# A change to a kernel

A Trainium2 kernel in Tile. Each change is traced through the code before it is run; then its result is given, and at the end why.

## The inputs

From the reference program:

~~~python
kernel_name = 'mk_gnn_preln_d4_gnn_r8_325fd7'
~~~

The reference program's inputs, by name, type and shape:

~~~text
x: float32 [1024, 512]
src: int32 [17408]
dst: int32 [17408]
edge_attr_4: float32 [17408, 4]
edge_attr_8: float32 [17408, 8]
edge_type_8: int32 [17408]
edge_weight: float32 [17408]
L0_gnn_weight: float32 [512, 512]
L0_gnn_bias: float32 [512]
L1_gnn_W_up0: float32 [128, 128]
L1_gnn_W_up1: float32 [128, 128]
L1_gnn_W_mlp1: float32 [8, 64]
L1_gnn_W_mlp2: float32 [64, 64]
L1_gnn_W_mlp3: float32 [64, 64]
L1_gnn_W_mlp4: float32 [64, 512]
L1_gnn_W_out0: float32 [256, 128]
L1_gnn_W_out1: float32 [256, 128]
L2_gnn_W1_0: float32 [512, 512]
L2_gnn_W1_1: float32 [512, 512]
L2_gnn_b1: float32 [512]
L2_gnn_gamma: float32 [512]
L2_gnn_beta: float32 [512]
L2_gnn_W2_0: float32 [512, 512]
L2_gnn_W2_1: float32 [512, 512]
L2_gnn_b2: float32 [512]
L3_gnn_basis0: float32 [4, 512, 512]
L3_gnn_comp0: float32 [8, 4]
L3_gnn_bias0: float32 [512]
L3_gnn_loop0: float32 [512, 512]
L3_gnn_basis1: float32 [4, 512, 512]
L3_gnn_comp1: float32 [8, 4]
L3_gnn_bias1: float32 [512]
L3_gnn_loop1: float32 [512, 512]
~~~

## The kernel

This version passes the check below. Parts that the changes do not touch are left out, as marked.

~~~python
import math
from contextlib import nullcontext
import concourse.bass as bass
import concourse.tile as tile
from concourse import mybir
from concourse.masks import make_identity
from concourse._compat import with_exitstack
F32 = mybir.dt.float32
F16 = mybir.dt.float16
BF16 = mybir.dt.bfloat16
I32 = mybir.dt.int32
AF = mybir.ActivationFunctionType
ALU = mybir.AluOpType
AX = mybir.AxisListType
DVE = mybir.EngineType.DVE
P = 128
N = 1024
NB = N // P
D = 512
KC = D // P
E = 17408
ET = E // P
MUL = 128
HID = 64
RB = 8
NREL = 8
NBAS = 4
SILU_2MOM = 1.679177
EPS = 1e-5
G = 2
NG = ET // G
W = 32
NY = 5
NQ = E // 1024
# ... lines 35 to 37 left out
def gnn_stack(ctx, tc, a, out, xtab, htabs, hidtab):
    nc = tc.nc
    PSUM = bass.MemoryType.PSUM
    psum = ctx.enter_context(tc.tile_pool(name="psum", bufs=4, space=PSUM))
    const = ctx.enter_context(tc.tile_pool(name="const", bufs=1))
    wpool = ctx.enter_context(tc.tile_pool(name="wpool", bufs=4))
    small = ctx.enter_context(tc.tile_pool(name="small", bufs=2))
    work = ctx.enter_context(tc.tile_pool(name="work", bufs=3))
    stage = const.tile([P, NB, D], F32, name="stage")
    setup_cm = tc.tile_pool(name="setup", bufs=1)
    setup = setup_cm.__enter__()
    def bank(name):
        return psum.tile([P, 512], F32, tag="bank", name=name)
    def bank2(name):
        return psum.tile([P, 2, 512], F32, tag="bank2", name=name, bufs=2)
    def row_bcast(ap, n):
        return bass.AP(tensor=ap.tensor, offset=ap.offset, ap=[[0, P], [1, n]])
    dg_i = setup.tile([NG, G * P], I32, name="dg_i")
# ... lines 56 to 67 stand in the diff
        return w
    def bias_row(name, key):
# ... lines 70 to 80 stand in the diff
    w_up0 = const.tile([P, MUL], F32, name="w_up0")
    w_up1 = const.tile([P, MUL], F32, name="w_up1")
    w_out0 = const.tile([P, 2, MUL], F32, name="w_out0")
# ... lines 84 to 95 stand in the diff
    ident16 = const.tile([P, P], F16, name="ident16")
    nc.gpsimd.tensor_copy(ident16, ident)
    one16 = const.tile([P, 1], F16, name="one16")
    nc.gpsimd.memset(one16, 1.0)
    iota = const.tile([P, N], F16, name="iota")
# ... lines 101 to 106 stand in the diff
    nc.gpsimd.memset(eps, EPS)
    settle = setup.tile([NG, NB - 1], F32, name="settle")
    nc.gpsimd.iota(settle, pattern=[[-17, NB - 1]], base=-21, channel_multiplier=2, allow_small_or_imprecise_dtypes=True)
    nc.vector.tensor_scalar(settle, settle, 0.0, float(P), op0=ALU.is_ge, op1=ALU.mult)
    floor = setup.tile([NG, 1], F32, name="floor")
    nc.vector.reduce_sum(floor, settle, axis=AX.X)
    dg_f = setup.tile([NG, G * P], F32, name="dg_f")
    nc.vector.tensor_copy(dg_f, dg_i)
    ext = setup.tile([NG, 2], F32, name="ext")
    nc.vector.tensor_reduce(ext[:, 0:1], dg_f, axis=AX.X, op=ALU.min)
    nc.vector.tensor_reduce(ext[:, 1:2], dg_f, axis=AX.X, op=ALU.max)
    nc.vector.tensor_scalar_min(ext[:, 0:1], ext[:, 0:1], float(N - W))
    nc.vector.tensor_scalar(ext[:, 1:2], ext[:, 1:2], ext[:, 0:1], float(W - 1), op0=ALU.subtract, op1=ALU.subtract)
    nc.vector.tensor_sub(floor, floor, ext[:, 0:1])
    nc.vector.tensor_max(ext[:, 1:2], ext[:, 1:2], floor)
    spread = setup.tile([NG, 2, NG], F32, name="spread")
    for j in range(2):
        nc.vector.tensor_scalar(spread[:, j, :], ident[:NG, :NG], ext[:, j : j + 1], None, op0=ALU.mult)
    pe = bank("p_ext")
    nc.tensor.matmul(pe[:, : 2 * NG], ones, spread.rearrange("g j h -> g (j h)"), start=True, stop=True)
    base_f = const.tile([P, NG], F32, name="base_f")
    nc.vector.tensor_copy(base_f, pe[:, :NG])
    base_i = const.tile([1, NG], I32, name="base_i")
    nc.vector.tensor_copy(base_i, pe[:1, :NG])
    S = 2048 // (G * P) - 1
    off = setup.tile([P, 3 * NG - 1 - S], F32, name="off")
    nc.vector.tensor_copy(off[:, :NG], pe[:, NG : 2 * NG])
    nc.vector.tensor_sub(off[:, NG : 2 * NG - 1], base_f[:, : NG - 1], base_f[:, 1:])
    nc.vector.scalar_tensor_tensor(off[:, 2 * NG - 1 :], base_f[:, : NG - S], float(W), base_f[:, S:], op0=ALU.add, op1=ALU.subtract)
    far = setup.tile([P, 1], F32, name="far")
    nc.vector.reduce_max(far, off, axis=AX.X)
    wide = const.tile([P, 1], I32, name="wide")
    flagged = nc.vector.tensor_scalar(wide, far, 0.5, None, op0=ALU.is_gt).ins
    general = nc.values_load(wide[0:1, 0:1], min_val=0, max_val=1,
                             skip_runtime_bounds_check_because="a comparison's result is 0 or 1")
# ... lines 142 to 154 stand in the diff
        nc.vector.tensor_scalar(nm, mv[:, 0:1], rs, -1.0, op0=ALU.mult, op1=ALU.mult)
        return rs, nm
    def norm_relu(h, xn, name):
        rs, nm = stats(xn, name)
        nc.scalar.activation(h, xn, AF.Relu, bias=nm, scale=rs)
    def whole(t, c):
        return t[:, c * P : (c + 1) * P]
    def normed(n, name):
# ... lines 163 to 175 stand in the diff
            nc.tensor.matmul(pz, hT[:, c, :], w[:, c, :], start=(c == 0), stop=(c == KC - 1))
        return pz
    def lagged(*stages):
        for n in range(NB + max(lag for _, lag in stages)):
            for stage, lag in stages:
                if 0 <= n - lag < NB:
                    stage(n - lag)
# ... lines 183 to 185 left out
                for j, z in enumerate(zs):
                    nc.tensor.matmul(pu, m[:, s, d * P : (d + 1) * P], z[:, s, :],
                                     start=(s == 0 and j == 0), stop=(s == NB - 1 and j == len(zs) - 1))
        return pus[0]
# ... lines 190 to 196 stand in the diff
    def gather(g, table, idx, t):
        nc.gpsimd.indirect_dma_start(
            out=g, out_offset=None, in_=table,
            in_offset=bass.IndirectOffsetOnAxis(ap=idx[:, t : t + 1], axis=0))
# ... lines 201 to 207 stand in the diff
    def dense0(n):
        nc.scalar.copy(zs0[:, n, :], dense(hT0[n], w_l0, f"pz0_{n}"))
    lagged((normed0, 0), (turned0, 2), (dense0, 3))
    setup_cm.__exit__(None, None, None)
    def stack(fast):
        src_f = const.tile([P, ET], F32, tag="src_f", name=f"src_f{fast}")
        dst_f = const.tile([P, ET], F32, tag="dst_f", name=f"dst_f{fast}")
        nc.vector.tensor_copy(dst_f, dst_i)
        if fast:
            nc.vector.tensor_tensor(
                dst_f.rearrange("p (g k) -> p g k", k=G), dst_f.rearrange("p (g k) -> p g k", k=G),
                base_f.unsqueeze(2).to_broadcast([P, NG, G]), op=ALU.subtract)
            ohw = const.tile([P, ET, W], F16, name="ohw")
        else:
            nc.vector.tensor_copy(src_f, src_i)
        def onehot(pool, f, t, dtype, tag, name):
            oh = pool.tile([P, N], dtype, tag=tag, name=name)
            nc.vector.tensor_scalar(oh, iota, f[:, t : t + 1], None, op0=ALU.is_equal)
            return oh
        cpool_cm = tc.tile_pool(name=f"cpool{fast}", bufs=1)
        cpool = cpool_cm.__enter__()
        cnt = cpool.tile([P, NB, N], F16 if fast else F32, name="cnt")
        l0_cm = tc.tile_pool(name=f"l0{fast}", bufs=1)
        l0 = l0_cm.__enter__()
        if fast:
            zero = cnt.rearrange("p i d -> p (i d)").bitcast(F32)
            nc.vector.memset(zero[:, : NB * N // 4], 0.0)
            nc.gpsimd.memset(zero[:, NB * N // 4 :], 0.0)
        feats = l0.tile([P, 3, 512], F32, name="feats")
# ... lines 237 to 246 stand in the diff
                                            (w_mlp2, SILU_2MOM / math.sqrt(HID)),
                                            (w_mlp3, SILU_2MOM / math.sqrt(HID)))):
# ... lines 249 to 255 stand in the diff
        NOW = 13 if fast else NQ
        layers = (step for q in range(NOW) for step in hidden(q))
        with tc.tile_pool(name=f"ohs{fast}", bufs=3 if fast else 4) as ohs:
            if fast:
                def place(op, by, name):
                    i = ohs.tile([P, ET], I32, name=f"{name}_i", bufs=1)
                    nc.vector.tensor_scalar(i, src_i, by, None, op0=op)
                    return i
                row = ohs.tile([P, ET], F16, name="row", bufs=1)
                nc.vector.tensor_copy(row, place(ALU.bitwise_and, P - 1, "low"))
                col_f = ohs.tile([P, ET], F32, name="col_f", bufs=1)
                nc.vector.tensor_copy(col_f, place(ALU.logical_shift_right, P.bit_length() - 1, "high"))
# ... lines 268 to 279 stand in the diff
                    if g * G % T == 0:
                        ro, co = nxt
                        j = g * G // T + 1
                        if j < ET // T:
                            nxt = places(row, P, j, "ro"), places(col, NB * W, j, "co")
# ... lines 285 to 298 stand in the diff
                B = 2
                for g in range(ET // B):
                    ts = range(g * B, (g + 1) * B)
                    so = [onehot(ohs, src_f, t, F16, "so", f"so_{t}") for t in ts]
                    do = [onehot(ohs, dst_f, t, F16, "do", f"do_{t}") for t in ts]
                    for i in range(NB):
                        for j in range(2):
                            ps = bank(f"pc_{g}_{i}_{j}")
                            for k in range(B):
                                nc.tensor.matmul(ps, so[k][:, i * P : (i + 1) * P], do[k][:, j * 512 : (j + 1) * 512],
                                                 start=(k == 0), stop=(k == B - 1))
                            part = cnt[:, i, j * 512 : (j + 1) * 512]
                            if g == 0:
# ... lines 312 to 317 stand in the diff
        if fast:
            for i in range(NB):
                for j in range(2):
                    pt = bank(f"pa_{i}_{j}")
                    part = slice(j * 512, (j + 1) * 512)
                    nc.tensor.matmul(pt, ident16, cnt[:, i, part], start=True, stop=False)
                    for q in range(4):
                        nc.tensor.matmul(pt[:, q * P : (q + 1) * P], cnt[:, 4 * j + q, i * P : (i + 1) * P], ident16,
                                         start=False, stop=(q == 3))
                    if j == 0:
                        nc.vector.tensor_scalar(adj[:, i, part], pt, 0.0, None, op0=ALU.is_gt)
                    else:
                        nc.scalar.activation(adj[:, i, part], pt, AF.Sign)
                diag = adj[:, i, i * P : (i + 1) * P]
                nc.vector.tensor_add(diag, diag, ident16)
            deg = bank("pdeg")[:, :NB]
            for d in range(NB):
                for s in range(NB):
                    nc.tensor.matmul(deg[:, d : d + 1], adj[:, s, d * P : (d + 1) * P], one16, start=(s == 0), stop=(s == NB - 1))
        else:
            deg = small.tile([P, NB], F32, tag="deg", name="deg0")
            for i in range(NB):
                for j in range(2):
                    pt = bank(f"pa_{i}_{j}")
                    for q in range(4):
                        nc.tensor.transpose(pt[:, q * P : (q + 1) * P], cnt[:, 4 * j + q, i * P : (i + 1) * P], ident)
                    part = adj[:, i, j * 512 : (j + 1) * 512]
                    nc.vector.tensor_add(part, pt, cnt[:, i, j * 512 : (j + 1) * 512])
                nc.vector.tensor_scalar(adj[:, i, :], adj[:, i, :], 0.0, None, op0=ALU.is_gt)
                diag = adj[:, i, i * P : (i + 1) * P]
                nc.vector.tensor_add(diag, diag, ident)
                nc.vector.reduce_sum(deg[:, i : i + 1], adj[:, i, :], axis=AX.X)
        sq = small.tile([P, NB], F32, tag="sq", name="sq0")
        nc.scalar.activation(sq, deg, AF.Sqrt)
# ... lines 352 to 357 stand in the diff
        else:
# ... lines 359 to 369 stand in the diff
            h1[d] = normed(d, "l1")
        def turned1(n):
            hT1[n] = transposed(h1[n], f"l1_{n}", lambda t, c: t[:, :MUL] if c == 0 else t[:, MUL + c - 1 :: 3])
        def up1(n):
            pu = bank(f"pup_{n}")
            for c in range(KC):
                nc.tensor.matmul(pu[:, c * P : (c + 1) * P], hT1[n][:, c, :], w_up0 if c == 0 else w_up1, start=True, stop=True)
            up = l0b.tile([P, D], F32, tag="up", name=f"up_{n}", bufs=2)
            nc.scalar.mul(up, pu, 1.0 / math.sqrt(MUL))
            nc.sync.dma_start(xtab[n * P : (n + 1) * P, :], up)
        half = NB // 2
        pus = [b[:, j, :] for b in (bank2("pu0_0"), bank2("pu0_2")) for j in range(2)]
        propagate(adj, terms, range(half), pus)
        for d in range(half):
            update0(d, pus[d])
        for d in range(half, NB):
            update0(d, propagate(adj, terms, [d], [bank(f"pu0_{d}")]))
            turn, up = (((0,), ()), ((1, 2), (0,)), ((3, 4), (1, 2)), ((5,), (3, 4)))[d - half]
            for n in up:
                up1(n)
# ... lines 390 to 392 left out
        order = [late[q + k] for q in range(0, len(late), 2) for _ in range(3) for k in range(2) if q + k < len(late)]
        def fill(n):
            for _ in range(n):
                if order:
# ... lines 397 to 411 stand in the diff
        l1 = l1_cm.__enter__()
        acc = l1.tile([P, 8, N], F32, tag="acc", name="acc1", bufs=1)
        if fast:
# ... lines 415 to 430 stand in the diff
                    nc.tensor.matmul(pw[:, k, :], hq[q][:, (t % 4) * P : (t % 4 + 1) * P], w_mlp4[:, t // 4 % 2, :],
                                     start=True, stop=True)
                w = pw.rearrange("p k (j u) -> p k j u", u=MUL)
                s0 = s[:, :, :MUL]
                s1 = s[:, :, MUL:].rearrange("p k (m u) -> p k m u", m=3)
                msg = l1e.tile([P, G, 6, MUL], F32, tag="msg", name=f"msg_{g}")
                dot = l1e.tile([P, G, 3, MUL], F32, tag="dot", name=f"dot_{g}", bufs=2 if fast else 1)
                for k in range(G):
                    for m in range(3):
                        nc.scalar.activation(dot[:, k, m, :], s1[:, k, m, :], AF.Copy, scale=ea[:, g * G + k, 1 + m : 2 + m])
                nc.vector.tensor_mul(msg[:, :, 0:2, :], w[:, :, 0:2, :], s0.unsqueeze(2).to_broadcast([P, G, 2, MUL]))
                nc.vector.tensor_mul(msg[:, :, 2:5, :], s1, w[:, :, 2:3, :].to_broadcast([P, G, 3, MUL]))
# ... lines 443 to 452 left out
            if fast:
                def weighted(g):
                    yo = l1e.tile([P, G, NY, W], F32, tag="yo", name=f"yo_{g}")
                    ts = slice(g * G, (g + 1) * G)
                    for k in range(G):
                        t = g * G + k
                        nc.gpsimd.tensor_mul(yo[:, k], ohw[:, t, :].unsqueeze(1).to_broadcast([P, NY, W]),
# ... lines 460 to 465 stand in the diff
                        nxt = message(g + 1), weighted(g + 1)
                    ps = bank(f"pg_{g}")[:, : 8 * W].rearrange("p (b w) -> p b w", w=W)
                    prods = [list(blocks(msg[:, k], lambda y, n, k=k: yo[:, k, y : y + n, :])) for k in range(G)]
                    for i in range(len(prods[0])):
                        for k in range(G):
# ... lines 471 to 478 stand in the diff
                    for j in range(2):
                        for y, bl in ((0, ((0, 0), (2, 5), (3, 6), (4, 7))), (1, ((1, 2),)), (2, ((1, 3),)), (3, ((1, 4),)), (4, ((5, 1),))):
                            yo = l1e.tile([P, G, 512], F32, tag="yo", name=f"yo_{g}_{j}_{y}")
                            for k in range(G):
                                t = g * G + k
                                nc.vector.tensor_scalar(yo[:, k, :], iota[:, j * 512 : (j + 1) * 512], dst_f[:, t : t + 1],
                                                        ea[:, t, y : y + 1], op0=ALU.is_equal, op1=ALU.mult)
                            for c, b in bl:
                                ps = bank(f"pg_{g}_{j}_{b}")
                                for k in range(G):
                                    nc.tensor.matmul(ps, msg[:, k, c, :], yo[:, k, :], start=(k == 0), stop=(k == G - 1))
                                part = acc[:, b, j * 512 : (j + 1) * 512]
                                if first:
# ... lines 492 to 503 stand in the diff
        sq = small.tile([P, NB], F32, tag="sq", name="sq2")
        nc.scalar.activation(sq, deg, AF.Sqrt)
        dinv = small.tile([P, NB], F32, tag="dinv", name="dinv2")
        nc.vector.reciprocal(dinv, sq)
        nc.vector.tensor_mul(dinv, dinv, has)
        ndinv = small.tile([P, NB], F32, tag="ndinv", name="ndinv2")
        nc.vector.tensor_scalar(ndinv, dinv, -1.0, None, op0=ALU.mult)
        with tc.tile_pool(name=f"l2{fast}", bufs=1) as l2:
            if fast:
                parts = l2.tile([P, 3, NB, D], BF16, tag="parts1", name="parts1")
                terms1 = [parts[:, j] for j in range(3)]
            else:
                terms1 = [l2.tile([P, NB, D], F32, tag="parts1", name="zs2")]
            y = stage
            h2 = {}
            scale = SILU_2MOM / math.sqrt(HID) / (math.sqrt(2 * MUL) * 10.0)
# ... lines 520 to 523 left out
            def out1(n):
                po = bank(f"po_{n}")
                ns = slice(n * P, (n + 1) * P)
                for c in range(KC):
                    w = w_out0 if c == 0 else w_out1
                    bl = (0, 1) if c == 0 else (1 + c, 4 + c)
                    for k, b in enumerate(bl):
                        nc.tensor.matmul(po[:, c * P : (c + 1) * P], acc[:, b, ns], w[:, k, :], start=(k == 0), stop=(k == 1))
                nc.vector.scalar_tensor_tensor(x[:, n, :MUL], po[:, :MUL], scale, x[:, n, :MUL], op0=ALU.mult, op1=ALU.add)
                xm = x[:, n, MUL:].rearrange("p (u m) -> p m u", m=3)
                nc.vector.scalar_tensor_tensor(xm, po[:, MUL:].rearrange("p (m u) -> p m u", m=3), scale, xm, op0=ALU.mult, op1=ALU.add)
                h2[n] = normed(n, "l2")
            hT2 = {}
            def turned2(n):
                hT2[n] = transposed(h2[n], f"c1_{n}")
            def dense1(n):
                hT = hT2[n]
                pz = dense(hT, w_l2[1], f"pz1_{n}")
                if fast:
                    split(l2, terms1, n, pz, dinv[:, n : n + 1], f"1_{n}")
                else:
# ... lines 545 to 551 stand in the diff
            else:
                terms2 = [l1.tile([P, NB, D], F32, tag="acc", name="zs3", bufs=1)]
            def prop1(d):
                pu = propagate(cnt, terms1, [d], [bank(f"pu1_{d}")])
                yd = y[:, d, :]
                nc.vector.scalar_tensor_tensor(yd, pu, ndinv[:, d : d + 1], yd, op0=ALU.mult, op1=ALU.add)
                rs, nm = stats(yd, f"c1_{d}")
                nc.scalar.activation(yd, yd, AF.Identity, bias=nm, scale=rs)
                nc.vector.tensor_mul(yd, yd, gamma)
                nc.vector.tensor_add(yd, yd, beta)
                nc.vector.scalar_tensor_tensor(yd, yd, 0.01, yd, op0=ALU.mult, op1=ALU.max)
                nc.gpsimd.tensor_add(x[:, d, :], x[:, d, :], b2)
            def turned3(n):
                hT2[n] = transposed(y[:, n, :], f"c2_{n}")
            def dense2(n):
                hT = hT2[n]
                pz = dense(hT, w_l2[3], f"pz2_{n}")
                if fast:
                    split(l2, terms2, n, pz, dinv[:, n : n + 1], f"2_{n}")
                else:
# ... lines 572 to 588 stand in the diff
                    ws.append(load_w(a[f"L3_gnn_basis{l}"][b], f"basis{l}_{b}{fast}"))
                return ws, bias_row(f"L3_gnn_bias{l}", f"l3_{l}{fast}")
            w3, brow = weights(0)
            hb = stage
            h3, hT3 = {}, {}
            def prop2(d):
                pu = propagate(cnt, terms2, [d], [bank(f"pu2_{d}")])
                nc.vector.scalar_tensor_tensor(x[:, d, :], pu, ndinv[:, d : d + 1], x[:, d, :], op0=ALU.mult, op1=ALU.add)
# ... lines 597 to 606 stand in the diff
            sums = l3.tile([P, KC, NBAS, N], F32, name="sums")
            if fast:
                nc.vector.memset(sums[:, 0], 0.0)
                nc.vector.memset(sums[:, 1, 0:2], 0.0)
                nc.scalar.activation(sums[:, 2], nil.to_broadcast([P, NBAS * N]).rearrange("p (b d) -> p b d", b=NBAS), AF.Copy)
                nc.scalar.activation(sums[:, 1, 2:4], nil.to_broadcast([P, 2 * N]).rearrange("p (b d) -> p b d", b=2), AF.Copy)
                nc.gpsimd.memset(sums[:, 3], 0.0)
            def ready(l, n, po):
                if l == 0:
                    nc.vector.tensor_add(hb[:, n, :], hb[:, n, :], po)
                    nc.scalar.activation(hb[:, n, :], hb[:, n, :], AF.Relu)
                    nc.sync.dma_start(htabs[1][n * P : (n + 1) * P, :], hb[:, n, :])
# ... lines 619 to 623 left out
            def products(l, n, w3):
                po = bank2(f"po3_{l}_{n}")[:, 0, :]
                for b in range(NBAS):
                    for c in range(KC):
                        nc.tensor.matmul(po, sums[:, c, b, n * P : (n + 1) * P], w3[1 + b][:, c, :],
                                         start=(b == 0 and c == 0), stop=(b == NBAS - 1 and c == KC - 1))
                        if b == NBAS - 1 and c == KC - 1:
                            ready(l, n, po)
                        yield
            for l in range(2):
                if l == 1:
                    w3, brow = weights(l)
                w = l3.tile([P, KC, D], F32, tag="w4", name=f"basis{l}_{NBAS - 1}{fast}")
                nc.sync.dma_start(w, a[f"L3_gnn_basis{l}"][NBAS - 1].rearrange("(c p) o -> p c o", p=P))
                w3.append(w)
                with tc.tile_pool(name=f"l3e{l}{fast}", bufs=3 if fast else 1, reuse_waits="tile") as l3e:
                    def turned5(n):
                        hT3[n] = transposed(hb[:, n, :], f"l3_1_{n}")
                    def loop1(n):
                        nc.vector.tensor_add(x[:, n, :], x[:, n, :], dense(hT3[n], w3[0], f"pl_1_{n}"))
# ... lines 644 to 655 stand in the diff
                        def weighted(g):
                            wo = l3e.tile([P, G, NBAS, W], F32, tag="wo", name=f"wo_{l}_{g}")
                            ts = slice(g * G, (g + 1) * G)
                            nc.vector.tensor_mul(wo, ohw[:, ts, :].unsqueeze(2).to_broadcast([P, G, NBAS, W]),
                                                 cw[:, l, ts, :].unsqueeze(3).to_broadcast([P, G, NBAS, W]))
                            return wo
                        todo = (step for n in range(NB) for step in products(l, n, w3))
                        given = 0
                        nxt = gathered(0), weighted(0)
                        for g in range(NG):
                            m, wo = nxt
                            if g + 1 < NG:
                                nxt = gathered(g + 1), weighted(g + 1)
                            ps = bank(f"ps_{l}_{g}")
                            for c in range(KC):
# ... lines 671 to 676 stand in the diff
                                    next(todo)
                                    given += 1
                            part = sums.rearrange("p c b d -> p (c b) d")[:, :, bass.ds(base(g), W)]
                            nc.vector.tensor_add(part, part, ps.rearrange("p (i w) -> p i w", w=W))
                        for _ in todo:
                            pass
                    else:
                        for g in range(NG):
                            m = gathered(g)
                            for b in range(NBAS):
                                for j in range(2):
                                    wo = l3e.tile([P, G, 512], F32, tag="wo", name=f"wo_{l}_{g}_{b}_{j}")
                                    for k in range(G):
                                        t = g * G + k
                                        nc.vector.tensor_scalar(wo[:, k, :], iota[:, j * 512 : (j + 1) * 512], dst_f[:, t : t + 1],
                                                                cw[:, l, t, b : b + 1], op0=ALU.is_equal, op1=ALU.mult)
                                    for c in range(KC):
                                        ps = bank(f"ps_{l}_{g}_{b}_{j}_{c}")
# ... lines 695 to 697 left out
                                        part = sums[:, c, b, j * 512 : (j + 1) * 512]
# ... lines 699 to 702 left out
                        for n in range(NB):
                            for _ in products(l, n, w3):
# ... lines 705 to 709 left out
def kernel(**inputs):
    import numpy as np
# ... lines 712 to 715 left out
    def put(name, v):
        v = np.ascontiguousarray(v)
        arrays[f"in_{name}_dram"] = v
        aps[name] = nc.dram_tensor(f"in_{name}_dram", v.shape, mybir.dt.from_np(v.dtype), kind="ExternalInput").ap()
    for name, v in inputs.items():
# ... lines 721 to 733 stand in the diff
            for j in range(P // (2 * RB)):
                for i in range(2):
                    f[(2 * j + i) * RB : (2 * j + i + 1) * RB, j, i * HID : (i + 1) * HID] = v
            v = f
        elif name in ("L1_gnn_W_mlp2", "L1_gnn_W_mlp3"):
            f = np.zeros((P, P), v.dtype)
# ... lines 740 to 742 left out
        elif name == "L1_gnn_W_mlp4":
            f = np.zeros((P, 2, 4 * MUL), v.dtype)
# ... lines 745 to 748 left out
    out = nc.dram_tensor("out_0_dram", (N, D), F32, kind="ExternalOutput").ap()
    xtab = nc.dram_tensor("xtab_dram", (N, D), F32, kind="Internal").ap()
    htabs = [nc.dram_tensor(f"htab{l}_dram", (N, D), F32, kind="Internal").ap() for l in range(2)]
    hidtab = nc.dram_tensor("hidtab_dram", (NQ * P, 512), F32, kind="Internal").ap()
# ... lines 753 to 756 left out
~~~

## The check

Each version is built for the chip and then run in the instruction-level simulator with its race detector on. The run must end, and the outputs must be finite and agree with the reference within bounds. A version can fail by a data race, a semaphore race, a deadlock, NaN or inf, wrong values, a read of memory that it has not written, or a refusal by the build. The simulator fills memory that was never written with NaN and refuses most reads of bytes that still belong to an earlier tile. Tile gives a tile its slot at its first write; tiles of one tag take their slots in the order in which the code first writes them, while other ready work may be reordered; a deadlock over slots is found when the kernel is built.

## Change 1, to the kernel above

~~~diff
--- before.py
+++ after.py
@@ -56,12 +56,11 @@
     nc.sync.dma_start(dg_i, a["dst_groups"])
     src_i = const.tile([P, ET], I32, name="src_i")
     dst_i = const.tile([P, ET], I32, name="dst_i")
-    nc.scalar.dma_start(dst_i, a["dst"])
-    nc.sync.dma_start(src_i, a["src"])
     x = const.tile([P, NB, D], F32, name="x")
     xv = a["x"].rearrange("(n p) d -> p n d", p=P)
-    for n in range(0, NB, 2):
-        nc.scalar.dma_start(x[:, n : n + 2], xv[:, n : n + 2])
+    for n in (0, 1, 2, 4, 6):
+        ns = slice(n, n + (1 if n < 2 else 2))
+        nc.scalar.dma_start(x[:, ns], xv[:, ns])
     def load_w(ap, name):
         w = wpool.tile([P, KC, D], F32, tag="w", name=name)
         nc.sync.dma_start(w, ap.rearrange("(c p) o -> p c o", p=P))
@@ -70,11 +69,14 @@
         r = wpool.tile([P, D], F32, tag="row", name=f"row_{key}")
         nc.sync.dma_start(r, row_bcast(a[name], D))
         return r
-    w_l0 = load_w(a["L0_gnn_weight"], "w_l0")
-    et_i = const.tile([P, ET], I32, name="et_i")
+    w_l0 = wpool.tile([P, KC, D], F32, tag="w", name="w_l0")
+    for c in range(KC):
+        nc.sync.dma_start(w_l0[:, c], a["L0_gnn_weight"][c * P : (c + 1) * P, :])
+    nc.scalar.dma_start(dst_i, a["dst"])
+    nc.sync.dma_start(src_i, a["src"])
     ew = const.tile([P, ET], F32, name="ew")
     ea = const.tile([P, ET, NY], F32, name="ea")
-    comps = const.tile([P, 2, NREL, NBAS], F32, name="comps")
+    comps = const.tile([P, 2, 8, NBAS], F32, name="comps")
     w_mlp2 = const.tile([P, P], F32, name="w_mlp2")
     w_mlp3 = const.tile([P, P], F32, name="w_mlp3")
     w_mlp4 = const.tile([P, 2, 4 * MUL], F32, name="w_mlp4")
@@ -84,12 +86,12 @@
     w_out1 = const.tile([P, 2, MUL], F32, name="w_out1")
     def load_rest():
         for t, key in ((w_up0, "L1_gnn_W_up0"), (w_up1, "L1_gnn_W_up1"), (w_mlp4, "L1_gnn_W_mlp4"), (ea, "edge_attr_4"),
-                       (et_i, "edge_type_8"), (ew, "edge_weight")):
+                       (ew, "edge_weight")):
             nc.sync.dma_start(t, a[key])
         for t, key in ((w_out0, "L1_gnn_W_out0"), (w_out1, "L1_gnn_W_out1")):
             nc.sync.dma_start(t, a[key].rearrange("(c p) o -> p c o", p=P))
         for l in range(2):
-            nc.sync.dma_start(comps[:, l].rearrange("p r b -> p (r b)"), row_bcast(a[f"L3_gnn_comp{l}"], NREL * NBAS))
+            nc.sync.dma_start(comps[:, l], a[f"L3_gnn_comp{l}"])
         nc.gpsimd.tensor_scalar(w_out0[:, 1, :], w_out0[:, 1, :], 1.0 / math.sqrt(3.0), None, op0=ALU.mult)
     ident = const.tile([P, P], F32, name="ident")
     make_identity(nc, ident)
@@ -101,6 +103,11 @@
     nc.gpsimd.iota(iota, pattern=[[1, N]], base=0, channel_multiplier=0, allow_small_or_imprecise_dtypes=True)
     ones = setup.tile([NG, P], F32, name="ones")
     nc.gpsimd.memset(ones, 1.0)
+    r8_i = setup.tile([P, 1], I32, name="r8_i")
+    nc.gpsimd.iota(r8_i, pattern=[[0, 1]], base=0, channel_multiplier=1)
+    nc.vector.tensor_scalar(r8_i, r8_i, NREL - 1, None, op0=ALU.bitwise_and)
+    r8 = const.tile([P, 1], F32, name="r8")
+    nc.vector.tensor_copy(r8, r8_i)
     nil = const.tile([P, 1], F32, name="nil")
     nc.gpsimd.memset(nil, 0.0)
     eps = const.tile([P, 1], F32, name="eps")
@@ -142,13 +149,19 @@
     def base(g):
         return nc.values_load(base_i[0:1, g : g + 1], engines=[DVE], min_val=0, max_val=N - W,
                               skip_runtime_bounds_check_because="node numbers are at least 0, and the base is cut at N - W")
+    def root_table(after):
+        r = small.tile([P, 1], F32, tag="root", name="root")
+        with tc.issue_after(after) if after is not None else nullcontext():
+            nc.scalar.activation(r, nil, AF.Sqrt)
+    root_table(None)
+    rooted = []
     def stats(xn, name):
         st = small.tile([P, 6], F32, tag="st", name=f"st_{name}")
         mv = small.tile([P, 2], F32, tag="mv", name=f"mv_{name}")
         nc.vector.bn_stats(st, xn)
         nc.vector.bn_aggr(mv, st)
         sd = small.tile([P, 1], F32, tag="sd", name=f"sd_{name}")
-        nc.scalar.activation(sd, mv[:, 1:2], AF.Sqrt, bias=eps, scale=1.0)
+        rooted.append(nc.scalar.activation(sd, mv[:, 1:2], AF.Sqrt, bias=eps, scale=1.0).ins)
         rs = small.tile([P, 1], F32, tag="rs", name=f"rs_{name}")
         nc.vector.reciprocal(rs, sd)
         nm = small.tile([P, 1], F32, tag="nm", name=f"nm_{name}")
@@ -163,13 +176,13 @@
         h = work.tile([P, D], F32, tag="h", name=f"h{name}_{n}", bufs=4)
         norm_relu(h, x[:, n, :], f"{name}_{n}")
         return h
-    def transposed(h, name, chunk=whole):
+    def transposed(h, name, chunk=whole, out=None):
         pt = bank(f"pt_{name}")
         for c in range(KC):
             nc.tensor.transpose(pt[:, c * P : (c + 1) * P], chunk(h, c), ident)
-        hT = work.tile([P, KC, P], F32, tag="hT", name=f"hT_{name}")
-        nc.scalar.copy(hT.rearrange("p c q -> p (c q)"), pt)
-        return hT
+        hT = work.tile([P, D], F32, tag="hT", name=f"hT_{name}") if out is None else out
+        nc.scalar.copy(hT, pt)
+        return hT.rearrange("p (c q) -> p c q", q=P)
     def dense(hT, w, name):
         pz = bank(name)
         for c in range(KC):
@@ -190,7 +203,10 @@
     def split(pool, terms, n, z, scale, name):
         hi, mid, lo = (t[:, n, :] for t in terms)
         nc.scalar.activation(hi, z, AF.Copy, scale=scale)
-        rest = pool.tile([P, D], F32, tag="rest", name=f"rest_{name}", bufs=2)
+        if pool is work:
+            rest = work.tile([P, D], F32, tag="h", name=f"rest_{name}", bufs=4)
+        else:
+            rest = pool.tile([P, D], F32, tag="rest", name=f"rest_{name}", bufs=2)
         nc.vector.scalar_tensor_tensor(rest, z, scale, hi, op0=ALU.mult, op1=ALU.subtract)
         nc.scalar.copy(mid, rest)
         return nc.vector.tensor_sub(lo, rest, mid).ins
@@ -201,7 +217,7 @@
     zs0 = stage
     h0, hT0 = {}, {}
     def normed0(n):
-        with tc.issue_after(flagged):
+        with tc.issue_after(flagged) if n > 1 else nullcontext():
             h0[n] = normed(n, "l0")
     def turned0(n):
         hT0[n] = transposed(h0[n], f"l0_{n}")
@@ -237,10 +253,22 @@
         nc.sync.dma_start(feats, a["edge_attr_8"].rearrange("(f p) e -> p f e", p=P))
         w_mlp1 = l0.tile([P, P // (2 * RB), P], F32, name="w_mlp1")
         nc.sync.dma_start(w_mlp1, a["L1_gnn_W_mlp1"])
+        def relations(pool):
+            types = pool.tile([P, E // 8], I32, name="types")
+            for k in range(2):
+                nc.sync.dma_start(types[k * 64 : (k + 1) * 64],
+                                  bass.AP(tensor=a["edge_type_8"].tensor, offset=0, ap=[[E // 8, 8], [0, 8], [1, E // 8]]))
+            return types
+        def related(types):
+            rel = types.bitcast(F32)
+            nc.vector.tensor_scalar(rel, types, r8, None, op0=ALU.is_equal)
+            return rel
+        if fast:
+            types = relations(l0)
         nc.sync.dma_start(w_mlp2, a["L1_gnn_W_mlp2"])
         nc.sync.dma_start(w_mlp3, a["L1_gnn_W_mlp3"])
         load_rest()
-        written = {}
+        written, active = {}, []
         def hidden(q):
             f = feats[:, q // 8, :]
             for i, (w, scale) in enumerate(((w_mlp1[:, q % 8, :], 1.0 / math.sqrt(RB)),
@@ -249,7 +277,7 @@
                 pm = bank(f"pm_{q}_{i}")
                 nc.tensor.matmul(pm, w, f, start=True, stop=True)
                 f = l0.tile([P, 512], F32, tag="hid", name=f"hid_{q}_{i}", bufs=4)
-                nc.scalar.activation(f, pm, AF.Silu, scale=scale)
+                active.append(nc.scalar.activation(f, pm, AF.Silu, scale=scale).ins)
                 if i == 2:
                     written[q] = nc.sync.dma_start(hidtab[q * P : (q + 1) * P, :], f).ins
                 yield
@@ -268,12 +296,13 @@
                 col = ohs.tile([P, ET], F16, name="col", bufs=1)
                 nc.vector.scalar_tensor_tensor(col, col_f, float(W), dst_f, op0=ALU.mult, op1=ALU.add)
                 T = 8
-                ramp = ohs.tile([P, NB * W, T], F16, name="ramp", bufs=1)
-                nc.gpsimd.iota(ramp, pattern=[[1, NB * W], [0, T]], base=0, channel_multiplier=0, allow_small_or_imprecise_dtypes=True)
+                ramp = ohs.tile([P, NB * W, 2], F16, name="ramp", bufs=1)
+                nc.gpsimd.iota(ramp, pattern=[[1, NB * W], [0, 2]], base=0, channel_multiplier=0, allow_small_or_imprecise_dtypes=True)
                 def places(f, n, j, name):
-                    oh = ohs.tile([P, n, T], F16, tag=name, name=f"{name}_{j}")
-                    nc.vector.tensor_tensor(oh, ramp[:, :n, :], f[:, j * T : (j + 1) * T].unsqueeze(1).to_broadcast([P, n, T]),
-                                            op=ALU.is_equal)
+                    oh = ohs.tile([P, T // 2, n, 2], F16, tag=name, name=f"{name}_{j}")
+                    two = f[:, j * T : (j + 1) * T].rearrange("p (h k) -> p h k", k=2)
+                    nc.vector.tensor_tensor(oh, ramp[:, :n, :].unsqueeze(1).to_broadcast([P, T // 2, n, 2]),
+                                            two.unsqueeze(2).to_broadcast([P, T // 2, n, 2]), op=ALU.is_equal)
                     return oh
                 nxt = places(row, P, 0, "ro"), places(col, NB * W, 0, "co")
                 for g in range(NG):
@@ -285,14 +314,11 @@
                     pc = bank(f"pc_{g}")[:, : NB * W]
                     for k in range(G):
                         t = (g * G + k) % T
-                        nc.tensor.matmul(pc, ro[:, :, t], co[:, :, t], start=(k == 0), stop=(k == G - 1))
+                        nc.tensor.matmul(pc, ro[:, t // 2, :, t % 2], co[:, t // 2, :, t % 2], start=(k == 0), stop=(k == G - 1))
                     for _ in range((g + 1) * 3 * NOW // NG - g * 3 * NOW // NG):
                         next(layers)
                     part = cnt[:, :, bass.ds(base(g), W)]
                     nc.vector.tensor_add(part, part, pc.rearrange("p (i w) -> p i w", w=W))
-                nc.vector.tensor_tensor(
-                    ohw, dst_f.unsqueeze(2).to_broadcast([P, ET, W]),
-                    iota[:, :W].unsqueeze(1).to_broadcast([P, ET, W]), op=ALU.is_equal)
             else:
                 for _ in layers:
                     pass
@@ -312,6 +338,13 @@
                                 nc.vector.tensor_copy(part, ps)
                             else:
                                 nc.vector.tensor_add(part, part, ps)
+        root_table(active[-1])
+        hq = {}
+        def fetch(q):
+            hq[q] = small.tile([P, 512], F32, tag="hq", name=f"hq_{q}", bufs=2)
+            nc.sync.dma_start(hq[q], hidtab[q * P : (q + 1) * P, :])
+        fetch(0)
+        fetch(1)
         l0b_cm = tc.tile_pool(name=f"l0b{fast}", bufs=2)
         l0b = l0b_cm.__enter__()
         adj = l0b.tile([P, NB, N], F16 if fast else F32, name="adj", bufs=1)
@@ -352,6 +385,10 @@
         dinv = small.tile([P, NB], F32, tag="dinv", name="dinv0")
         nc.vector.reciprocal(dinv, sq)
         bias0 = bias_row("L0_gnn_bias", f"0{fast}")
+        gate = small.tile([P, NB], F32, tag="gate", name="gate")
+        with tc.issue_after(nc.gpsimd.tensor_copy(gate, dinv).ins):
+            for n in range(NB):
+                nc.gpsimd.tensor_add(x[:, n, :], x[:, n, :], bias0)
         if fast:
             parts = l0b.tile([P, 3, NB, D], BF16, name="parts0", bufs=1)
             terms = [parts[:, j] for j in range(3)]
@@ -359,11 +396,15 @@
             terms = [zs0]
         for n in range(NB):
             if fast:
-                last = split(l0b, terms, n, zs0[:, n, :], dinv[:, n : n + 1], f"0_{n}")
+                last = split(work, terms, n, zs0[:, n, :], dinv[:, n : n + 1], f"0_{n}")
             else:
                 nc.scalar.activation(zs0[:, n, :], zs0[:, n, :], AF.Copy, scale=dinv[:, n : n + 1])
-        for n in range(NB):
-            nc.gpsimd.tensor_add(x[:, n, :], x[:, n, :], bias0)
+        with tc.issue_after(last) if fast else nullcontext():
+            if fast:
+                nc.vector.tensor_tensor(
+                    ohw, dst_f.unsqueeze(2).to_broadcast([P, ET, W]),
+                    iota[:, :W].unsqueeze(1).to_broadcast([P, ET, W]), op=ALU.is_equal)
+                rel = related(types)
         h1, hT1 = {}, {}
         def update0(d, pu):
             nc.vector.scalar_tensor_tensor(x[:, d, :], pu, dinv[:, d : d + 1], x[:, d, :], op0=ALU.mult, op1=ALU.add)
@@ -397,15 +438,33 @@
                     next(order.pop(0))
         turned1(6)
         up1(5)
-        fill(2)
+        cw = const.tile([P, 2, ET, NBAS], F32, tag="cw", name=f"cw{fast}")
+        def coefficients(rel):
+            TB = ET // 8
+            for j in range(0, TB, 8):
+                nj = min(8, TB - j)
+                pr = bank(f"pr_{j}")
+                for i in range(nj):
+                    nc.tensor.matmul(pr[:, i * 64 : (i + 1) * 64], rel[:, (j + i) * P : (j + i + 1) * P],
+                                     comps.rearrange("p l k b -> p (l k b)"), start=True, stop=True)
+                pv = pr[:, : nj * 64].rearrange("p (i l k b) -> p i l k b", i=nj, l=2, k=8)
+                for l in range(2):
+                    nc.vector.tensor_tensor(
+                        cw[:, l].rearrange("p (k i) b -> p i k b", k=8)[:, j : j + nj], pv[:, :, l],
+                        ew.rearrange("p (k i) -> p i k", k=8)[:, j : j + nj].unsqueeze(3).to_broadcast([P, nj, 8, NBAS]), op=ALU.mult)
+        if fast:
+            coefficients(rel)
         up1(6)
-        fill(2)
         turned1(7)
-        fill(2)
-        up1(7)
-        fill(len(order))
+        with tc.issue_after(rooted[-1]):
+            fill(2)
+            up1(7)
+            fill(len(order))
         l0b_cm.__exit__(None, None, None)
         l0_cm.__exit__(None, None, None)
+        if not fast:
+            with tc.tile_pool(name="rels", bufs=1) as rels:
+                coefficients(related(relations(rels)))
         with tc.issue_after(written[4]):
             w_l2 = [load_w(a[f"L2_gnn_W{l}_{j}"], f"w_l2_{l}{j}{fast}") for l in (1, 2) for j in (0, 1)]
         l1_cm = tc.tile_pool(name=f"l1{fast}", bufs=2, reuse_waits="tile")
@@ -415,16 +474,17 @@
             nc.vector.memset(acc[:, 0:3], 0.0)
             nc.scalar.activation(acc[:, 3:6], nil.to_broadcast([P, 3 * N]).rearrange("p (b d) -> p b d", b=3), AF.Copy)
             nc.gpsimd.memset(acc[:, 6:8], 0.0)
+        deg = small.tile([P, NB], F32, tag="deg", name="deg2")
+        def degree(i):
+            nc.vector.reduce_sum(deg[:, i : i + 1], cnt[:, i, :], axis=AX.X)
         with tc.tile_pool(name=f"l1e{fast}", bufs=2 if fast else 1, reuse_waits="tile") as l1e:
-            hq = {}
             def message(g):
                 s = l1e.tile([P, G, D], F32, tag="s", name=f"s_{g}", bufs=3 if fast else 1)
                 for k in range(G):
                     gather(s[:, k, :], xtab, src_i, g * G + k)
                 q = g * G // 8
                 if q not in hq:
-                    hq[q] = l1.tile([P, 512], F32, tag="hq", name=f"hq_{q}", bufs=2)
-                    (nc.sync if q > 1 else nc.scalar).dma_start(hq[q], hidtab[q * P : (q + 1) * P, :])
+                    fetch(q)
                 pw = bank2(f"pw_{g}")
                 for k in range(G):
                     t = g * G + k
@@ -460,6 +520,7 @@
                                              ea[:, t, :].unsqueeze(2).to_broadcast([P, NY, W]))
                     return yo
                 nxt = message(0), weighted(0)
+                spread_out = {NG // 2 + 3 * i: i for i in range(NB)}
                 for g in range(NG):
                     msg, yo = nxt
                     if g + 1 < NG:
@@ -471,8 +532,13 @@
                             lhsT, rhs, b, n = prods[k][i]
                             nc.tensor.matmul(ps[:, b : b + n, :], lhsT, rhs, start=(k == 0), stop=(k == G - 1))
                     part = acc[:, :, bass.ds(base(g), W)]
-                    nc.vector.tensor_add(part, part, ps)
+                    added = nc.vector.tensor_add(part, part, ps).ins
+                    if g in spread_out:
+                        with tc.issue_after(added):
+                            degree(spread_out[g])
             else:
+                for i in range(NB):
+                    degree(i)
                 for g in range(NG):
                     msg = message(g)
                     first = g == 0
@@ -492,12 +558,6 @@
                                     nc.vector.tensor_copy(part, ps)
                                 else:
                                     nc.vector.tensor_add(part, part, ps)
-        et_f = const.tile([P, ET], F32, tag="et_f", name=f"et_f{fast}")
-        cw = const.tile([P, 2, ET, NBAS], F32, tag="cw", name=f"cw{fast}")
-        deg = small.tile([P, NB], F32, tag="deg", name="deg2")
-        with tc.issue_after(last) if fast else nullcontext():
-            for i in range(NB):
-                nc.vector.reduce_sum(deg[:, i : i + 1], cnt[:, i, :], axis=AX.X)
         has = small.tile([P, NB], F32, tag="has", name="has")
         nc.vector.tensor_scalar(has, deg, 0.0, None, op0=ALU.is_gt)
         nc.vector.tensor_scalar_max(deg, deg, 1.0)
@@ -545,7 +605,7 @@
                     nc.scalar.activation(terms1[0][:, n, :], pz, AF.Copy, scale=dinv[:, n : n + 1])
                 py = dense(hT, w_l2[0], f"py1_{n}")
                 nc.vector.tensor_add(y[:, n, :], b1, py)
-            lagged((out1, 0), (turned2, 2), (dense1, 3))
+            lagged((out1, 0), (dense1, 3), (turned2, 2))
             if fast:
                 parts = l1.tile([P, 3, NB, D], BF16, tag="acc", name="parts2", bufs=1)
                 terms2 = [parts[:, j] for j in range(3)]
@@ -572,17 +632,7 @@
                     nc.scalar.activation(terms2[0][:, n, :], pz, AF.Copy, scale=dinv[:, n : n + 1])
                 py = dense(hT, w_l2[2], f"py2_{n}")
                 nc.vector.tensor_add(x[:, n, :], x[:, n, :], py)
-            lagged((prop1, 0), (turned3, 1), (dense2, 2))
-            nc.vector.tensor_copy(et_f, et_i)
-            rel = l2.tile([P, 2, ET, NREL], F32, tag="parts1", name="rel")
-            eo, ec = rel[:, 0], rel[:, 1]
-            nc.vector.tensor_tensor(eo, et_f.unsqueeze(2).to_broadcast([P, ET, NREL]),
-                                    iota[:, :NREL].unsqueeze(1).to_broadcast([P, ET, NREL]), op=ALU.is_equal)
-            for l in range(2):
-                for b in range(NBAS):
-                    nc.vector.tensor_mul(ec, eo, comps[:, l, :, b].unsqueeze(1).to_broadcast([P, ET, NREL]))
-                    nc.vector.reduce_sum(cw[:, l, :, b], ec, axis=AX.X)
-                nc.vector.tensor_mul(cw[:, l], cw[:, l], ew.unsqueeze(2).to_broadcast([P, ET, NBAS]))
+            lagged((prop1, 0), (dense2, 2), (turned3, 1))
             def weights(l):
                 ws = [load_w(a[f"L3_gnn_loop{l}"], f"loop{l}{fast}")]
                 for b in range(NBAS - 1):
@@ -597,10 +647,13 @@
                 h3[d] = normed(d, "l3")
                 nc.sync.dma_start(htabs[0][d * P : (d + 1) * P, :], h3[d])
             def turned4(n):
-                hT3[n] = transposed(h3[n], f"l3_0_{n}")
+                hT3[n] = transposed(h3[n], f"l3_0_{n}", out=hb[:, n, :])
             def loop0(n):
-                nc.vector.tensor_add(hb[:, n, :], dense(hT3[n], w3[0], f"pl_0_{n}"), brow)
-            lagged((prop2, 0), (turned4, 1), (loop0, 2))
+                nc.vector.tensor_add(hb[:, n, :], dense(hT3[n], w3_0[0], f"pl_0_{n}"), brow_0)
+            w3_0, brow_0 = w3, brow
+            lagged((prop2, 0), (turned4, 2))
+            for n in range(3 if fast else NB):
+                loop0(n)
         l1_cm.__exit__(None, None, None)
         cpool_cm.__exit__(None, None, None)
         with tc.tile_pool(name=f"l3{fast}", bufs=1, reuse_waits="tile") as l3:
@@ -644,12 +697,12 @@
                         nc.gpsimd.tensor_add(x[:, n, :], x[:, n, :], brow)
                     if l == 1:
                         lagged((turned5, 0), (loop1, 1))
+                    homes = 5 * [(l3e, "m", 5)] + 4 * [(work, "h", 4)] + 2 * [(small, "hq", 2)]
                     def gathered(g):
                         m = []
                         for k in range(G):
-                            own = (g * G + k) % 11 < 7
-                            m.append((l3e if own else work).tile([P, D], F32, tag="m" if own else "h", name=f"m_{l}_{g}_{k}",
-                                                                 bufs=7 if own else 4))
+                            pool, tag, bufs = homes[(g * G + k) % len(homes)]
+                            m.append(pool.tile([P, D], F32, tag=tag, name=f"m_{l}_{g}_{k}", bufs=bufs))
                             gather(m[k], htabs[l], src_i, g * G + k)
                         return m
                     if fast:
@@ -671,6 +724,8 @@
                                 for k in range(G):
                                     nc.tensor.matmul(ps[:, c * P : (c + 1) * P], m[k][:, c * P : (c + 1) * P],
                                                      wo[:, k].rearrange("p b w -> p (b w)"), start=(k == 0), stop=(k == G - 1))
+                            if l == 0 and g % 2 == 0 and 3 + g // 2 < NB:
+                                loop0(3 + g // 2)
                             done = sum(settled(n) <= g for n in range(NB - 1))
                             for _ in range(2):
                                 if given < done * NBAS * KC:
@@ -721,13 +776,18 @@
         v = np.asarray(v)
         if name == "dst":
             put("dst_groups", v.reshape(NG, G * P))
-        if name in ("src", "dst", "edge_type_8", "edge_weight"):
+        if name in ("src", "dst", "edge_weight"):
             v = v.reshape(ET, P).T
         elif name == "edge_attr_4":
             v = np.concatenate([v, np.ones((E, 1), v.dtype)], axis=1).reshape(ET, P, NY).transpose(1, 0, 2)
         elif name == "edge_attr_8":
             f = np.zeros((3 * P, 512), v.dtype)
             f[: E // 512 * RB] = v.reshape(E // 512, 512, RB).transpose(0, 2, 1).reshape(-1, 512)
+            v = f
+        elif name in ("L3_gnn_comp0", "L3_gnn_comp1"):
+            f = np.zeros((P, 8, NBAS), v.dtype)
+            for k in range(8):
+                f[k * NREL : (k + 1) * NREL, k] = v
             v = f
         elif name == "L1_gnn_W_mlp1":
             f = np.zeros((P, P // (2 * RB), P), v.dtype)
~~~

### Trace

**1. Hunks in order.**
- Loads: `x` in five DMAs (n = 0, 1, 2, 4, 6); `w_l0` in four chunk DMAs; `dst_i`/`src_i` moved later; `et_i` dropped.
- `comps` becomes [P,2,8,NBAS], loaded from a host block matrix.
- `r8` is new (const); `root` and `gate` are new tags in `small`.
- `rooted` and `active` collect instructions for `issue_after`.
- `transposed` gains `out=`; the first layer's `split` takes `rest` from `work` tag "h".
- `types` is new in `l0`, with `rel` in place on it; `cw` now comes from matmuls into banks `pr_j`.
- `ramp`/`places` get a new layout; `ohw` moves after the splits.
- `hq` moves to `small`, with `fetch(0)` and `fetch(1)` early.
- Bias adds come before the splits; fills come later; `degree` is spread over the edge loop.
- Lag orders change; `turned4` writes into `hb`; `loop0` is partly inside the last edge loop.
- `homes` replaces the seven-slot `m` ring.

**2. Loads.** The `x` slices are 0:1, 1:2, 2:4, 4:6, 6:8, so all eight blocks are written. `w_l0[:, c]` is [P,512] from rows c·128 to c·128+127, the mapping of `(c p) o -> p c o`. `src_i` and `dst_i` are still written before their first reads in `stack`.

**3. Relation coefficients: do the indices match?**
- E/8 = 2176 = 17·128. The source AP `[[E // 8, 8], [0, 8], [1, E // 8]]` puts chunk k on partitions 8k..8k+7, and the two DMAs fill 0–63 and 64–127.
- `r8` is p & 7, so `rel[8k+r, e]` is 1 when edge k·2176+e has type r.
- The host sets `f[k * NREL : (k + 1) * NREL, k] = v`, and rows 64–127 stay zero. The duplicate half adds nothing and holds no NaN.
- Trips j = 0, 8, 16 give nj = 8, 8, 1. Bytes per bank are 8·64·4 = 2048, exactly one bank.
- Output column (l,k,b) is the coefficient of tile k·17+j+i. `cw` and `ew` are split `(k i)` with k = 8, so i runs to 17: the same tile.
- Each 64-column matmul has `start=True` and is a one-matmul group. The Trainium skill's PSUM page says the flag clears bits, not data, so earlier columns survive.

The destination of the `types` DMA is [64,2176] and the source [8,8,2176], with equal counts in equal order. The Trainium skill does not say whether the builder wants equal ranks; this stays an unknown, not a finding.

**4. In-place `rel`.** `types.bitcast(F32)` has the same 4-byte elements at the same addresses. Input and output coincide exactly, so the two-port split of an SBUF operation never reads an already written position of another element.

**5. `places`.** `oh[h, n, k] = (ramp[n] == f[2h+k])`. The reader takes `ro[:, t // 2, :, t % 2]`; for t = 5 that is h = 2, k = 1, column 5. For the last group t is 6 and 7. Three free dimensions also occur in the `msg` products.

**6. Space in the fast branch.**
- const: `stage` and `x` 32768; index, weight and attribute tiles to 45568; `ident`, `ident16`, `one16`, `iota` 2848; `r8`, `nil`, `eps` 96; `base_f`, `base_i`, `wide` 608; `src_f`, `dst_f` 1088; `ohw` 8704; `cw` 4352. Total 63264.
- wpool 40960, work 14336, small 4864 including `hq` 4096. Sum 123424.
- `cnt` 16384; `l0` 6144+4096+8704+8192 = 27136; `l0b` 16384+24576+4096 = 45056. Peak 212000.

The limit is about 208 KiB (about 212,800), so about 800 bytes remain. The layer-3 general peak is 123424+65536+8192+10240+4096 = 211488, against 212416 in the old version. The general `l0b` peak is 123424+32768+18432+36864 = 211488. All fit on the printed lines.

**7. `rest` in tag "h".** Eight rests rotate over four slots. Each is released by its `tensor_sub(lo, rest, mid)`, and the `h1` tiles come later. Nothing a rest needs waits on `h1`, so no cycle arises.

**8. `issue_after` edges.** `active[-1]` is the last Silu traced: (g+1)·39//68 reaches 39 at g = 67, so 13·3 steps ran. `rooted[-1]` is the Sqrt of `normed(7, "l1")`, traced before the fills. Could it depend on a fill? It needs `x[7]`, `adj` and `terms`, none of which a fill writes, and fills take their banks after `pt_l1_7`. The edges point forward in code only.

**9. `hq`.** Blocks 0 and 1 are written in `hidden` before `fetch(0)` in code, and Tile tracks the DRAM access. q = g//4; `message(8)` fetches 2 into the slot last read by `message(3)`. Steps 13–16 finish at `fill(len(order))` before any fetch of them.

**10. Bias adds and `ohw`.** The adds on `x` precede every `update0` in code; `gate` reads `dinv` from SBUF, legal for GpSimd. `ohw` is written before `weighted(0)`, from the `dst_f` already reduced by `base_f`.

**11. `degree`.** The keys are 34, 37, …, 55, all below 68, so eight columns are written before `has`. `cnt` is not changed in that loop. The general branch runs all eight first.

**12. Lags.** With `(dense1, 3), (turned2, 2)`, trip 3 runs `dense1(0)`, whose transpose came in trip 2. `dense2` and `turned3` have the same shape. `h3` with lag 2 holds three of four slots.

**13. `turned4` in `hb`: does anything still need `stage`?** `hb` and `y` are the same tile. `turned3(n)`, the last printed reader of `y`, precedes in code. `loop0(n)` reads `hb[:, n, :]` in the matmuls and overwrites it with the DVE add after `pz`, which already depends on them. `loop0(3..7)` runs at g = 0, 2, 4, 6, 8. The definition of `settled` is left out; the table gives 2g ≥ 21+17n, so block 0 settles near g = 11, after g = 8, and `ready(0, n)` adds onto a finished `hb`. `w3_0` and `brow_0` are kept while later loads wait for their slots.

**14. `homes`.** Eleven places have rings 5, 4, 2. Two groups hold four tiles at once, and at most two consecutive ones are `hq`. Once the rings have filled, each slot's predecessor in the same layer's loop is eleven gathers back, in an earlier group.

**15. Weighing.** No fault was found. The riskiest new access is the in-place reuse of `hb`, closed by the matmul-to-PSUM dependency inside `loop0`. Remaining doubt is the margin of about 800 bytes and the rank of the `types` DMA. The version is expected to pass.

Verdict before the run: it passes the check (chance of passing: 80 in 100).

### Result

The version passed the check.

## Why change 1 passed

A near version produced NaN or inf:

~~~text
NonfiniteError: nm_l2_0_41654 has 2 nonfinite elements, 1.5625%
~~~

From that version to this one (the hunks that bear on the fault; 7 others are left out):

~~~diff
--- before.py
+++ after.py
@@ -153,6 +161,8 @@
         nc.vector.bn_stats(st, xn)
         nc.vector.bn_aggr(mv, st)
+        sd = small.tile([P, 1], F32, tag="sd", name=f"sd_{name}")
+        rooted.append(nc.scalar.activation(sd, mv[:, 1:2], AF.Sqrt, bias=eps, scale=1.0).ins)
         rs = small.tile([P, 1], F32, tag="rs", name=f"rs_{name}")
-        nc.vector.tensor_scalar(rs, mv[:, 1:2], EPS, -0.5, op0=ALU.add, op1=ALU.mult)
+        nc.vector.reciprocal(rs, sd)
         nm = small.tile([P, 1], F32, tag="nm", name=f"nm_{name}")
         nc.vector.tensor_scalar(nm, mv[:, 0:1], rs, -1.0, op0=ALU.mult, op1=ALU.mult)
@@ -370,6 +381,8 @@
                 nc.vector.tensor_add(diag, diag, ident)
                 nc.vector.reduce_sum(deg[:, i : i + 1], adj[:, i, :], axis=AX.X)
+        sq = small.tile([P, NB], F32, tag="sq", name="sq0")
+        nc.scalar.activation(sq, deg, AF.Sqrt)
         dinv = small.tile([P, NB], F32, tag="dinv", name="dinv0")
-        nc.vector.tensor_scalar(dinv, deg, -0.5, None, op0=ALU.mult)
+        nc.vector.reciprocal(dinv, sq)
         bias0 = bias_row("L0_gnn_bias", f"0{fast}")
         gate = small.tile([P, NB], F32, tag="gate", name="gate")
@@ -550,6 +562,8 @@
         nc.vector.tensor_scalar(has, deg, 0.0, None, op0=ALU.is_gt)
         nc.vector.tensor_scalar_max(deg, deg, 1.0)
+        sq = small.tile([P, NB], F32, tag="sq", name="sq2")
+        nc.scalar.activation(sq, deg, AF.Sqrt)
         dinv = small.tile([P, NB], F32, tag="dinv", name="dinv2")
-        nc.vector.tensor_scalar(dinv, deg, -0.5, None, op0=ALU.mult)
+        nc.vector.reciprocal(dinv, sq)
         nc.vector.tensor_mul(dinv, dinv, has)
         ndinv = small.tile([P, NB], F32, tag="ndinv", name="ndinv2")
~~~

Among the printed hunks, the near version differs first at the Sqrt in `stats`, which this change edits. The passing version keeps its operands, `nc.scalar.activation(sd, mv[:, 1:2], AF.Sqrt, bias=eps, scale=1.0)`, and only collects the instruction. With `nc.vector.reciprocal(rs, sd)` that gives 1/sqrt(var + EPS).

The near version has `nc.vector.tensor_scalar(rs, mv[:, 1:2], EPS, -0.5, op0=ALU.add, op1=ALU.mult)`. A multiply by -0.5 is not a power: `rs` becomes -(var + EPS)/2, so each norm grows with the variance instead of removing it. Its `dinv0` is likewise deg·(-0.5) where the passing code takes a reciprocal of a Sqrt, and it scales the first layer twice, in `split` or the Copy and in `update0`. `dinv2` has the same error, but is used after the norm that the message names.

The message names `nm_l2_0` with 2 nonfinite elements, 1.5625% of 128 rows. `nm` is mean · `rs` · -1, so the likely route is growth over the layers until that product overflows fp32 in two rows; the intermediate values are not printed. That `rs` and `dinv0` are wrong scales follows from the code's arithmetic alone.

The other new risk, `hT3` in `hb`, does no harm because `loop0` adds from `pz`, whose matmuls have already read `hb[:, n, :]`.

On a chip. No chip run of this version is shown, and a pass in the simulator leaves that open.

The trace in hindsight. The forecast was right. Steps 3, 6, 13 and 14 carry it: the recounts agree, among them nj = 8, 8, 1 from TB = 17, const 63264, the peak 212000 against about 208 KiB, and the old 212416.

One gap: step 8 follows the Sqrt of `normed(7, "l1")` only as an ordering anchor; no step checks that the wrapped Sqrt keeps bias, scale and its reciprocal, which is where the near version fails. Step 13 rests partly on the left-out `settled`, inferred from the table.

The result settles both open doubts for build and simulator: the [64, 2176] destination against the [8, 8, 2176] source, and the margin of about 800 bytes.

To carry over. When a change rewrites or wraps the instructions of a normalisation, work out the scale as a formula: Sqrt followed by reciprocal gives an inverse root, while a multiply by -0.5 gives a negative multiple that grows with the variance or degree.
